# A change to a kernel

A Trainium2 kernel in raw Bass. Each change is traced through the code before it is run; then its result is given, and at the end why.

## The inputs

From the reference program:

~~~python
kernel_name = 'mk_sandwich_d2_jaxref_r8_f75e14'
~~~

The reference program's inputs, by name, type and shape:

~~~text
L0_attn_x: float32 [1, 2048, 256]
L0_attn_Wq: float32 [256, 2048]
L0_attn_Wk: float32 [256, 2048]
L0_attn_Wv: float32 [256, 2048]
L0_attn_Wo: float32 [2048, 256]
L0_attn_betas: float32 [1, 16, 1, 128]
L0_ffn_w_gate: float32 [1024, 256]
L0_ffn_w_up: float32 [1024, 256]
L0_ffn_w_down: float32 [256, 1024]
L1_attn_w_qkv: float32 [768, 256]
L1_attn_b_qkv: float32 [768]
L1_attn_w_out: float32 [256, 256]
L1_attn_b_out: float32 [256]
L1_ffn_gate_w: int32 [1024, 256]
L1_ffn_gate_scale: float32 [1024]
L1_ffn_up_w: int32 [1024, 256]
L1_ffn_up_scale: float32 [1024]
L1_ffn_down_w: int32 [256, 1024]
L1_ffn_down_scale: float32 [256]
~~~

## The kernel

This version passes the check below. Parts that the changes do not touch are left out, as marked.

~~~python
from contextlib import ExitStack
import concourse.bass as bass
from concourse import mybir
F32 = mybir.dt.float32
F32R = mybir.dt.float32r
BF16 = mybir.dt.bfloat16
I32 = mybir.dt.int32
ALU = mybir.AluOpType
ACT = mybir.ActivationFunctionType
AX_X = mybir.AxisListType.X
P = 128
D = 256
KD = D // P
T = 2048
TILES = T // P
CHUNK = 512
R = CHUNK // P
CHUNKS = T // CHUNK
# ... lines 19 to 21 left out
def reach(eng, sem, value):
    if isinstance(value, int) and value <= 0:
        return
    eng.wait_ge(sem, value)
def stand_alone(eng, passed):
    eng.sem_inc(passed, 1)
# ... lines 28 to 31 left out
def cols(n, width):
    return bass.ds(n * width, width)
class Mem:
# ... lines 35 to 42 left out
    def sb(self, name, shape, dt=F32):
        return self.ctx.enter_context(self.nc.sbuf_tensor(f"{self.phase}_{name}", shape, dt))
    def ps(self, name, shape, dt=F32):
        return self.ctx.enter_context(self.nc.psum_tensor(f"{self.phase}_{name}", shape, dt))
    def sem(self, name):
        self.sems.append(self.nc.alloc_semaphore(f"{self.phase}_{name}"))
        return self.sems[-1]
# ... lines 50 to 88 left out
    def __init__(self, m, core, name="turn"):
        self.core = core
        self.xn = m.sb(name + "_xn", [P, R, D])
        self.turned = m.ps(name + "_turned", [P, KD, CHUNK])
# ... lines 93 to 120 left out
        self.ident = m.sb("ident", [P, P])
    def hold_x(self, nc, ctx):
        self.x = Mem(nc, ctx, "core").sb("x", [P, TILES, D])
# ... lines 124 to 127 left out
def phase_input(nc, core, x_in):
    with ExitStack() as ctx:
# ... lines 130 to 141 left out
        def _(pool):
            pool.memset(core.ident[:], 0.0).then_inc(zeroed, 1)
            pool.wait_ge(zeroed, 1)
            pool.affine_select(out=core.ident[:], in_=core.ident[:], compare_op=ALU.not_equal, fill=1.0, base=0,
                               pattern=[[-1, P]], channel_multiplier=1).then_inc(ident_ready, 1)
# ... lines 147 to 170 left out
        self.core, self.bank_of = core, bank_of
# ... lines 172 to 190 left out
def phase_ffn(nc, core, name, w_gate, w_up, w_down, scales=None, out=None):
    ZERO_POINT = 128.0
    with ExitStack() as ctx:
# ... lines 194 to 221 left out
        stored = m.sem("stored")
# ... lines 223 to 230 left out
        for w, (src, hi, lo) in enumerate(((gate_src, gate_hi, gate_lo), (up_src, up_hi, up_lo))):
# ... lines 232 to 258 left out
        def _(pe):
# ... lines 260 to 273 left out
            def down(n, j):
# ... lines 275 to 277 left out
                for r in range(R):
                    at = slice(r * P, (r + 1) * P)
# ... lines 280 to 377 left out
HEADS = 16
DH = 128
SEG = 64
G = 4
# ... lines 382 to 390 left out
class Beat:
    def __init__(self, m, name, per=1):
        self.sem, self.per = m.sem(name), per
    def credit(self, eng):
        eng.sem_inc(self.sem, CREDIT)
    def at(self, n, m=None):
        return n * self.per + (CREDIT + (self.per if m is None else m))
    def wait(self, eng, n, m=None):
        eng.wait_ge(self.sem, self.at(n, m))
    def wait_alone(self, eng, passed, n, m=None):
        self.wait(eng, n, m)
        stand_alone(eng, passed)
    def wait_before(self, eng, n, back=1):
        eng.wait_ge(self.sem, n * self.per + (CREDIT + 1 - back))
def phase_memory_attention(nc, core, y_out, sigmoids, w_q, w_k, w_v, w_o, betas):
    with ExitStack() as ctx:
        m = Mem(nc, ctx, "mem")
        W = G * DH
# ... lines 409 to 426 left out
        probs = m.sb("probs", [P, G, P])
        row_max, neg_max = m.sb("row_max", [P, G]), m.sb("neg_max", [P, G])
        row_sum, inv_sum = m.sb("row_sum", [P, G]), m.sb("inv_sum", [P, G])
# ... lines 430 to 433 left out
        from_memory, weighted_memory, att = (m.sb(n, [P, W]) for n in ("from_memory", "weighted_memory", "att"))
# ... lines 435 to 438 left out
        out_ps = m.ps("out_ps", [P, W])
# ... lines 440 to 448 left out
        pool_passed, dve_passed = m.sem("pool_passed"), m.sem("dve_passed")
# ... lines 450 to 453 left out
        relued, exped = Beat(m, "relued", 4), Beat(m, "exped", 4)
# ... lines 455 to 458 left out
        max_ready, neg_ready = Beat(m, "max_ready"), Beat(m, "neg_ready")
# ... lines 460 to 469 left out
        KINDS = ("k", "q", "v", "k", "q", "v")
        EVEN, ODD = 0, 1
        Q_ROWS = {EVEN: slice(0, SEG), ODD: slice(SEG, P)}
        K_ROWS = {EVEN: slice(SEG, P), ODD: slice(0, SEG)}
# ... lines 474 to 476 left out
        class Pair:
            def __init__(self, g, i, b, p, kind):
# ... lines 479 to 481 left out
                ends = kind in ("switch", "last")
# ... lines 483 to 549 left out
        def _(pool):
            for s in (keyed, v_rest_ready, memory_weighted):
                s.credit(pool)
            def key_order(h, c, b, part):
                src, dst = ((core.xt_hi, keyed_hi[b]), (core.xt_lo, keyed_lo[b]))[part]
# ... lines 555 to 569 left out
            pool.affine_select(out=mask[:, 0:SEG], in_=mask[:, 0:SEG], compare_op=ALU.is_ge, fill=NEG, base=-SEG,
                               pattern=[[-1, SEG]], channel_multiplier=1).then_inc(mask_steps, 1)
            pool.affine_select(out=mask[:, SEG:P], in_=mask[:, SEG:P], compare_op=ALU.is_ge, fill=NEG, base=0,
                               pattern=[[-1, SEG]], channel_multiplier=1).then_inc(mask_steps, 1)
            pool.wait_ge(mask_steps, 3)
            pool.affine_select(out=mask[:, SEG:P], in_=mask[:, SEG:P], compare_op=ALU.is_ge, fill=NEG, base=SEG - 1,
                               pattern=[[0, SEG]], channel_multiplier=-1).then_inc(mask_steps, 1)
# ... lines 577 to 595 left out
        def _(pe):
            for s in (projected, scored, retrieved, updated, sigma_turned, probs_turned, att_turned, attended, y_ready):
                s.credit(pe)
            def unit(h, c, b, u):
# ... lines 600 to 608 left out
                kind, half = KINDS[u], u // 3
                w_h, w_l = hi["kqv".index(kind)], lo["kqv".index(kind)]
                if kind == "v":
                    at = slice(half * P, (half + 1) * P)
# ... lines 613 to 654 left out
            def update(n, seg):
# ... lines 656 to 658 left out
                rows = K_ROWS[seg]
# ... lines 660 to 729 left out
        def _(act):
# ... lines 731 to 737 left out
            def unit(h, b, u):
                projected.wait(act, h, u + 1)
                bank = proj_ps[:, u % 2, :]
                kind, half = KINDS[u], u // 3
# ... lines 742 to 745 left out
                dst = (k_t if kind == "k" else q_t)[b]
# ... lines 747 to 752 left out
            def retrieval(n, seg):
# ... lines 754 to 756 left out
                rows = Q_ROWS[seg]
                for h in range(G):
                    at = (h % 2) * (DH + 1)
# ... lines 760 to 777 left out
            for i in range(2):
                act.activation(o_hi[:, i * (HEADS // 2):(i + 1) * (HEADS // 2), :], raw_o[i], ACT.Copy).then_inc(o_hi_ready, 1)
            for u in range(UNITS):
                unit(0, 0, u)
            def pair(x):
# ... lines 783 to 789 left out
                act.activation(sigma_k[:], turn_ps[:], ACT.Copy).then_inc(sigma_k_ready.sem, 1)
# ... lines 791 to 806 left out
                act.activation(probs_t[:], turn_ps[:], ACT.Copy).then_inc(probs_t_ready.sem, 1)
# ... lines 808 to 814 left out
        def _(dve):
# ... lines 816 to 818 left out
            def split_weights(g, i):
                w_hi.wait(dve, g, i + 1)
                dve.tensor_tensor(lo[i][:], raw[i][:], hi[i][:].bitcast(F32), ALU.subtract).then_inc(w_lo.sem, 1)
            def unit(h, b, u):
                kind, half = KINDS[u], u // 3
# ... lines 824 to 826 left out
                exped.wait(dve, h, s + 1)
                heads = slice(2 * half, 2 * half + 2)
# ... lines 829 to 831 left out
                for seg in (EVEN, ODD):
                    to = 3 * seg if kind == "k" else 2 - seg
# ... lines 834 to 836 left out
                if kind == "k":
# ... lines 838 to 841 left out
                    dve.reduce_sum(z_step[b][:, heads, :, :].rearrange("p h t s -> p (h t) s"), keys,
                                   AX_X).then_inc(z_ready.sem, 1)
            def retrieval(x, seg):
                retrieved.wait(dve, x.n, seg + 1)
                dve.reciprocal(inv_den[:], read_ps[:, :, DH:2 * (DH + 1):DH + 1]).then_inc(den_ready.sem, 1)
                den_ready.wait(dve, x.n, seg + 1)
                rows = K_ROWS[seg]
                for h in range(G):
                    at = (h % 2) * (DH + 1)
# ... lines 851 to 857 left out
            def update(x, seg):
# ... lines 859 to 861 left out
                else:
                    dve.tensor_tensor(memory[:, :, 0:DH], memory[:, :, 0:DH], update_ps[:], ALU.subtract)
                    z = memory[:, :, DH]
                    dve.tensor_tensor(z, z, z_step[x.b][:, :, x.p, 1 - seg], ALU.add).then_inc(memory_ready.sem, 1)
            def score_max(n):
                scored.wait_alone(dve, dve_passed, n)
# ... lines 868 to 870 left out
                t.then_inc(max_ready.sem, 1)
                max_ready.wait(dve, n)
                dve.tensor_scalar(neg_max[:], row_max[:], -1.0, None, ALU.mult).then_inc(neg_ready.sem, 1)
# ... lines 874 to 882 left out
            def att_part(n, slot):
                att_hi_ready.wait(dve, n)
                columns = slice(slot * ROWS, (slot + 1) * ROWS)
                dve.tensor_tensor(att_lo[:, :, columns], turned_rows(), att_hi[:, :, columns].bitcast(F32),
                                  ALU.subtract).then_inc(att_lo_ready.sem, 1)
# ... lines 888 to 891 left out
            dve.tensor_scalar(beta_heads[:, 0, :], beta_heads[:, 0, :], 1.0, None, ALU.add).then_inc(beta_steps, 1)
            dve.wait_ge(beta_steps, 2)
            dve.reciprocal(beta_heads[:, 0, :], beta_heads[:, 0, :]).then_inc(beta_steps, 1)
            dve.wait_ge(beta_steps, 3)
            dve.tensor_scalar(beta_heads[:, 1, :], beta_heads[:, 0, :], -1.0, 1.0, ALU.mult, ALU.add).then_inc(beta_steps, 1)
            for i in range(2):
                dve.wait_ge(o_hi_ready, i + 1)
                part = slice(i * (HEADS // 2), (i + 1) * (HEADS // 2))
                dve.tensor_tensor(o_lo[:, part, :], raw_o[i], o_hi[:, part, :].bitcast(F32), ALU.subtract).then_inc(o_lo_ready, 1)
# ... lines 901 to 905 left out
            def pair(x):
# ... lines 907 to 925 left out
                dve.reciprocal(inv_sum[:], row_sum[:]).then_inc(inv_sum_ready.sem, 1)
# ... lines 927 to 932 left out
def phase_residual(nc, core, x_in, y_in, name):
    with ExitStack() as ctx:
# ... lines 935 to 941 left out
        def _(sp):
            for c in range(CHUNKS):
                for src, dst in ((y_in, y), (x_in[0], core.x)):
                    sp.dma_start(dst[:, c * R:(c + 1) * R, :],
                                 src[c * CHUNK:(c + 1) * CHUNK, :].rearrange("(a p) d -> p a d", p=P)).then_inc(loaded[c], 16)
        @block.vector
        def _(dve):
            def chunk(c):
# ... lines 950 to 955 left out
                dve.tensor_tensor(core.x_chunk(c), core.x_chunk(c), y_normed[:].rearrange("p a d -> p (a d)"),
                                  ALU.add).then_inc(x_updated, 1)
# ... lines 958 to 975 left out
H1 = 16
HD = 16
QB = (T // P)
TERMS = ((0, 0), (0, 1), (1, 0), (0, 2), (2, 0), (1, 1))
MAX_ROW = HD * len(TERMS)
STACK = MAX_ROW + 3
PARTS = 3
def phase_qkv(nc, core, values, w_qkv, b_qkv, q_parts, k_parts):
    NB = 3 * D // P
    QK = 4
    with ExitStack() as ctx:
        m = Mem(nc, ctx, "qkv")
        raw = m.sb("raw", [P, NB, D])
        w_hi, w_lo = m.sb("w_hi", [P, KD, NB * P], F32R), m.sb("w_lo", [P, KD, NB * P], F32R)
        bias = m.sb("bias", [P, NB])
        biased = m.sb("biased", [P, NB, CHUNK])
        rest = m.sb("rest", [P, QK, CHUNK])
        parts = m.sb("parts", [P, QK, PARTS, CHUNK], BF16)
        qkv_ps = m.ps("qkv_ps", [P, NB, CHUNK])
        v_ps = m.ps("v_ps", [P, 2, CHUNK])
        raw_loaded, bias_loaded = m.sem("raw_loaded"), m.sem("bias_loaded")
        projected, biased_ready = m.sem("projected"), m.sem("biased_ready")
# ... lines 998 to 1003 stand in the diff
        block = m.start()
        @block.sync
        def _(sp):
            sp.dma_start(raw[:], w_qkv.rearrange("(j p) n -> p j n", p=P)).then_inc(raw_loaded, 16)
            with nc.allow_non_contiguous_dma(reason="one bias per partition"):
                sp.dma_start(bias[:], b_qkv.rearrange("(j p) -> p j", p=P)).then_inc(bias_loaded, 16)
# ... lines 1010 to 1020 stand in the diff
            pe.wait_ge(turning.lo_ready, len(units))
            def turn_values(n, j):
                pe.wait_ge(biased_ready, NB * n + j + 1)
                reach(pe, v_copied, 2 * n + (j - QK) - 1)
                for r in range(R):
                    last = pe.transpose(v_ps[:, j - QK, r * P:(r + 1) * P], biased[:, j, r * P:(r + 1) * P], core.ident[:])
                last.then_inc(v_turned, 1)
            def chunk(n):
                for j in range(NB):
                    reach(pe, biased_ready, NB * n + j + 1 - NB)
                    for k in range(KD):
                        for i, (w, x) in enumerate(((w_hi, core.xt_hi), (w_hi, core.xt_lo), (w_lo, core.xt_hi))):
                            last = pe.matmul(qkv_ps[:, j, :], w[:, k, j * P:(j + 1) * P], x[:, k, cols(n, CHUNK)],
# ... lines 1034 to 1039 left out
        def _(dve):
            turning.dve(dve, units)
            dve.wait_ge(bias_loaded, 16)
            def chunk(n):
                for s in range(NB + 2):
                    if s < NB:
                        dve.wait_ge(projected, NB * n + s + 1)
                        if s < QK:
                            reach(dve, rest_ready, QK * n + s + 1 - QK)
                        else:
                            reach(dve, v_turned, 2 * n + (s - QK) + 1 - 2)
                        dve.tensor_scalar(biased[:, s, :], qkv_ps[:, s, :], bias[:, s:s + 1],
                                          HD ** -0.5 if s < 2 else 1.0, ALU.add, ALU.mult).then_inc(biased_ready, 1)
                    if 0 <= s - 1 < QK:
                        j = s - 1
                        dve.wait_ge(part0_ready, QK * n + j + 1)
                        dve.tensor_tensor(rest[:, j, :], biased[:, j, :], parts[:, j, 0, :], ALU.subtract).then_inc(rest_ready, 1)
                    if 0 <= s - 2 < QK:
                        j = s - 2
                        dve.wait_ge(part1_ready, QK * n + j + 1)
                        dve.tensor_tensor(parts[:, j, 2, :], rest[:, j, :], parts[:, j, 1, :], ALU.subtract).then_inc(part2_ready, 1)
            first_then_loop(dve, CHUNKS, chunk)
        @block.scalar
        def _(act):
            turning.act(act, units)
            def chunk(n):
# ... lines 1066 to 1072 stand in the diff
                        act.wait_ge(rest_ready, QK * n + j + 1)
                        act.activation(parts[:, j, 1, :], rest[:, j, :], ACT.Copy).then_inc(part1_ready, 1)
                for j in range(2):
                    act.wait_ge(v_turned, 2 * n + j + 1)
# ... lines 1077 to 1355 stand in the diff
        raw = m.sb("raw", [P, KD, D])
        w_hi, w_lo = m.sb("w_hi", [P, KD, D], F32R), m.sb("w_lo", [P, KD, D], F32R)
        bias = m.sb("bias", [P, D])
        att_hi, att_lo = m.sb("att_hi", [P, KD, CHUNK], F32R), m.sb("att_lo", [P, KD, CHUNK], F32R)
        y, y_normed = m.sb("y", [P, R, D]), m.sb("y_normed", [P, R, D])
        post, pre, turn = Stats(m, "post"), Stats(m, "pre"), Turn(m, core)
        att_ps, y_ps = m.ps("att_ps", [P, KD, CHUNK]), m.ps("y_ps", [P, R // 2, 2 * D])
        w_loaded, b_loaded = m.sem("w_loaded"), m.sem("b_loaded")
        att_chunk = m.sb("att_chunk", [P, R, D])
        att_staged, pool_passed = m.sem("att_staged"), m.sem("pool_passed")
# ... lines 1366 to 1371 left out
        def _(sp):
            sp.dma_start(raw[:], w_out.rearrange("(j p) n -> p j n", p=P)).then_inc(w_loaded, 16)
            sp.dma_start(bias[:], b_out.rearrange("(a n) -> a n", a=1).to_broadcast([P, D])).then_inc(b_loaded, 16)
        @block.tensor
        def _(pe):
            turning.pe(pe, units, lambda w: pe.wait_ge(w_loaded, 16))
            pe.wait_ge(turning.lo_ready, len(units))
            def chunk(c):
                reach(pe, att_lo_ready, KD * c)
                for k in range(KD):
                    for r in range(R):
                        last = pe.transpose(att_ps[:, k, r * P:(r + 1) * P], att_chunk[:, r, k * P:(k + 1) * P], core.ident[:])
# ... lines 1384 to 1386 left out
                for r in range(R):
                    at = slice(r * P, (r + 1) * P)
# ... lines 1389 to 1399 left out
        def _(pool):
            def chunk(c):
                reach(pool, att_turned, KD * c)
                stand_alone(pool, pool_passed)
                pool.tensor_copy(att_chunk[:], att[:, cols(c, R), :]).then_inc(att_staged, 1)
            first_then_loop(pool, CHUNKS, chunk)
        @block.scalar
        def _(act):
            turning.act(act, units)
            def chunk(c):
                reach(act, projected, c)
                for k in range(KD):
                    act.wait_ge(att_turned, KD * c + k + 1)
                    act.activation(att_hi[:, k, :], att_ps[:, k, :], ACT.Copy).then_inc(att_hi_ready, 1)
# ... lines 1414 to 1418 left out
        def _(dve):
            turning.dve(dve, units)
            dve.wait_ge(b_loaded, 16)
            def chunk(c):
                for k in range(KD):
                    dve.wait_ge(att_hi_ready, KD * c + k + 1)
                    dve.tensor_tensor(att_lo[:, k, :], att_ps[:, k, :], att_hi[:, k, :].bitcast(F32),
                                      ALU.subtract).then_inc(att_lo_ready, 1)
                dve.wait_ge(projected, c + 1)
                for r in range(R):
                    last = dve.tensor_tensor(y[:, r, :], y_ps[:, r // 2, (r % 2) * D:(r % 2 + 1) * D], bias[:], ALU.add)
# ... lines 1430 to 1435 left out
                dve.tensor_tensor(core.x_chunk(c), core.x_chunk(c), y_normed[:].rearrange("p a d -> p (a d)"),
                                  ALU.add).then_inc(x_updated, 1)
                dve.wait_ge(x_updated, c + 1)
                pre.dve_variance(dve, core.x_tile(c), c)
                pre.dve_rstd(dve, c)
                pre.dve_normalise(dve, lambda r: turn.xn[:, r, :], core.x_tile(c)).then_inc(turn.xn_ready, 1)
                turn.dve_lo(dve, c, c)
# ... lines 1443 to 1451 stand in the diff
        core = Core(nc, ctx)
        phase_input(nc, core, x)
        phase_memory_attention(nc, core, memory_att, sigmoids, w_q, w_k, w_v, w_o, betas)
        core.hold_x(nc, ctx)
        phase_residual(nc, core, x, memory_att, "res0")
        phase_ffn(nc, core, "ffn0", w_gate0, w_up0, w_down0)
# ... lines 1458 to 1464 stand in the diff
        "L0_ffn_w_gate", "L0_ffn_w_up", "L0_ffn_w_down",
        "L1_attn_w_qkv", "L1_attn_b_qkv", "L1_attn_w_out", "L1_attn_b_out",
        "L1_ffn_gate_w", "L1_ffn_gate_scale", "L1_ffn_up_w", "L1_ffn_up_scale", "L1_ffn_down_w", "L1_ffn_down_scale"]
def kernel(**inputs):
# ... lines 1469 to 1474 left out
    for name in _INS:
        a = np.ascontiguousarray(inputs[name])
        arrays[name] = a
        args.append(nc.dram_tensor(name, a.shape, mybir.dt.from_np(a.dtype), kind="ExternalInput").ap())
    out = nc.dram_tensor("out", (1, T, D), F32, kind="ExternalOutput").ap()
# ... lines 1480 to 1482 left out
~~~

## The check

Each version is built for the chip and then run in the instruction-level simulator with its race detector on. The run must end, and the outputs must be finite and agree with the reference within bounds. A version can fail by a data race, a semaphore race, a deadlock, NaN or inf, wrong values, a read of memory that it has not written, or a refusal by the build. The simulator fills memory that was never written with NaN and refuses most reads of bytes that still belong to an earlier tile.

## Change 1, to the kernel above

~~~diff
--- before.py
+++ after.py
@@ -998,6 +998,7 @@
         part0_ready, rest_ready, part1_ready, part2_ready = (m.sem(s) for s in ("part0_ready", "rest_ready", "part1_ready", "part2_ready"))
         stored = [m.sem(f"stored{j}") for j in range(QK)]
         v_turned, v_copied = m.sem("v_turned"), m.sem("v_copied")
+        STORES = (16 * PARTS, 16 * PARTS, 16, 16)
         turning = TurnWeights(m, core, lambda u: v_ps[:, u % 2, :])
         units = [([raw[:, j, k * P:(k + 1) * P] for j in range(j0, j0 + 3)], w_hi[:, k, j0 * P:(j0 + 3) * P],
                   w_lo[:, k, j0 * P:(j0 + 3) * P], 0) for k in range(KD) for j0 in (0, 3)]
@@ -1010,11 +1011,16 @@
             with sp.Fori(0, CHUNKS) as n:
                 for j in range(QK):
                     sp.wait_ge(part2_ready, QK * n + j + 1)
-                    dst = (q_parts, q_parts, k_parts, k_parts)[j]
-                    rows = slice((j % 2) * P, (j % 2 + 1) * P)
-                    sp.dma_start(dst[:, rows, cols(n, CHUNK)].rearrange("a p n -> p a n"), parts[:, j, :, :]).then_inc(stored[j], 16)
+                    if j < 2:
+                        heads = slice(j * (H1 // 2), (j + 1) * (H1 // 2))
+                        for part in range(PARTS):
+                            sp.dma_start(q_parts[part, :, bass.ds(n, 1), heads, :].rearrange("d c h n -> (c h) d n"),
+                                         parts[:, j, part, :]).then_inc(stored[j], 16)
+                    else:
+                        rows = slice((j % 2) * P, (j % 2 + 1) * P)
+                        sp.dma_start(k_parts[:, rows, cols(n, CHUNK)].rearrange("a p n -> p a n"), parts[:, j, :, :]).then_inc(stored[j], 16)
             for j in range(QK):
-                sp.wait_ge(stored[j], 16 * CHUNKS)
+                sp.wait_ge(stored[j], STORES[j] * CHUNKS)
         @block.tensor
         def _(pe):
             turning.pe(pe, units, lambda w: pe.wait_ge(raw_loaded, 16))
@@ -1066,7 +1072,7 @@
                 for s in range(QK + 1):
                     if s < QK:
                         act.wait_ge(biased_ready, NB * n + s + 1)
-                        reach(act, stored[s], 16 * n)
+                        reach(act, stored[s], STORES[s] * n)
                         act.activation(parts[:, s, 0, :], biased[:, s, :], ACT.Copy).then_inc(part0_ready, 1)
                     if s > 0:
                         j = s - 1
@@ -1077,279 +1083,240 @@
                     act.activation(values[:, cols(n, R), j * P:(j + 1) * P], v_ps[:, j, :].rearrange("p (a d) -> p a d", a=R),
                                    ACT.Copy).then_inc(v_copied, 1)
             first_then_loop(act, CHUNKS, chunk)
-def phase_attention(nc, core, att, values, q_parts, k_parts, max_parts):
+def phase_attention(nc, core, att, values, q_parts, k_parts):
     GROUPS1 = H1 // G
     with ExitStack() as ctx:
         m = Mem(nc, ctx, "att")
-        q_stack = m.sb("q_stack", [P, 2, G, T], BF16)
+        q_stack = m.sb("q_stack", [P, 2, CHUNKS, G, CHUNK], BF16)
         k_stack = m.sb("k_stack", [P, 2, G, T], BF16)
-        v_ones = m.sb("v_ones", [P, QB, G, 2 * HD])
+        v_ones = m.sb("v_ones", [P, 2, QB, G, 2 * HD])
         probs = m.sb("probs", [P, 2, 2, 2, CHUNK])
         causal = m.sb("causal", [P, P])
         masked = m.sb("masked", [P, 2, P])
-        maxima = m.sb("maxima", [P, G, QB, 5])
-        neg_max, row_max = m.sb("neg_max", [P, G * QB]), m.sb("row_max", [P, G * QB])
-        max_rest = m.sb("max_rest", [G * QB, 2, P])
-        max_split = m.sb("max_split", [G * QB, PARTS, P], BF16)
+        maxima = m.sb("maxima", [P, CHUNKS, G * R, 5])
+        neg_max, row_max = m.sb("neg_max", [P, G * R]), m.sb("row_max", [P, G * R])
+        max_rest = m.sb("max_rest", [G * R, 2, P])
+        max_split = m.sb("max_split", [G * R, PARTS, P], BF16)
         out_t = m.sb("out_t", [P, CHUNK])
         inv_sum = m.sb("inv_sum", [P, R, G])
         keyed_ps = m.ps("keyed_ps", [P, 2, 2, CHUNK])
         rows_ps = m.ps("rows_ps", [P, 2, CHUNK])
         out_ps = m.ps("out_ps", [P, CHUNK])
         misc_ps = m.ps("misc_ps", [P, CHUNK])
-        E_STEPS = [(c, kb) for c in range(CHUNKS) for kb in range(R * (c + 1))]
-        M_STEPS = [(c, r, kc) for c in range(CHUNKS) for r in range(R) for kc in range(c + 1)]
-        NS = len(E_STEPS)
-        N_DIAGONAL = CHUNKS * R
-        assert len(M_STEPS) == NS
-        stacks_loaded = Beat(m, "stacks_loaded", 16 * 2 * len(TERMS))
-        max_loaded = Beat(m, "max_loaded", 16)
-        max_stored = Beat(m, "max_stored", 16)
-        v_ones_ready = Beat(m, "v_ones_ready")
-        rows_scored, rows_reduced = Beat(m, "rows_scored", NS * G), Beat(m, "rows_reduced", NS * G)
-        max_ready, neg_max_ready, max_turned = Beat(m, "max_ready"), Beat(m, "neg_max_ready"), Beat(m, "max_turned")
-        split_steps, max_split_ready = Beat(m, "split_steps", 4), Beat(m, "max_split_ready")
-        keyed_scored, exped = Beat(m, "keyed_scored", NS * 2), Beat(m, "exped", NS * 2)
-        triangled = Beat(m, "triangled", N_DIAGONAL * 2)
-        weighted = Beat(m, "weighted", NS)
-        out_copied, out_turned, inv_ready, out_ready = (Beat(m, s, CHUNKS) for s in ("out_copied", "out_turned", "inv_ready", "out_ready"))
+        E_STEPS = [(g, c, kb) for g in range(GROUPS1) for c in range(CHUNKS) for kb in range(R * (c + 1))]
+        M_STEPS = [(g, c, r, kc) for g in range(GROUPS1) for c in range(CHUNKS) for r in range(R) for kc in range(c + 1)]
+        STEPS = len(E_STEPS)
+        assert len(M_STEPS) == STEPS
+        OF_GROUP = STEPS // GROUPS1
+        LEAD = OF_GROUP // 2
+        TURNS = STEPS + LEAD + 4
+        ends = [s for s in range(STEPS) if s + 1 == STEPS or E_STEPS[s][:2] != E_STEPS[s + 1][:2]]
+        diagonals = [s for s, (g, c, kb) in enumerate(E_STEPS) if kb >= R * c]
+        misc_uses = [[(what, ends.index(s)) for what, s in (("max", t - 1), ("out", t - 2 - LEAD)) if s in ends]
+                     for t in range(TURNS)]
+        uses_before = [sum(len(u) for u in misc_uses[:t]) for t in range(TURNS)]
+        stacks_loaded = [m.sem(f"stacks_loaded{i}") for i in range(2)]
+        STACKS = 16 * 2 * len(TERMS)
+        max_loaded = m.sem("max_loaded")
+        v_ones_ready = m.sem("v_ones_ready")
+        rows_scored, rows_reduced = m.sem("rows_scored"), m.sem("rows_reduced")
+        max_ready, neg_max_ready, max_turned = m.sem("max_ready"), m.sem("neg_max_ready"), m.sem("max_turned")
+        split_steps, max_split_ready = m.sem("split_steps"), m.sem("max_split_ready")
+        keyed_scored, exped = m.sem("keyed_scored"), m.sem("exped")
+        triangled = m.sem("triangled")
+        weighted = m.sem("weighted")
+        out_copied, out_turned, inv_ready, out_ready = (m.sem(s) for s in ("out_copied", "out_turned", "inv_ready", "out_ready"))
+        misc_read = m.sem("misc_read")
         prepared, ones_rows = m.sem("prepared"), m.sem("ones_rows")
-        pool_passed, dve_passed, pe_passed = m.sem("pool_passed"), m.sem("dve_passed"), m.sem("pe_passed")
-        slot = lambda g: g % 2
         block = m.start()
-        def passes(eng, prologue, group):
-            prologue(0)
-            with eng.Fori(0, GROUPS1 - 1) as g:
-                group(g, False)
-            group(GROUPS1 - 1, True)
+        def off_of(s):
+            g, c, kb = E_STEPS[s]
+            return max(0, kb - R * c) * P
         @block.sync
         def _(sp):
-            stacks_loaded.credit(sp), max_loaded.credit(sp), max_stored.credit(sp)
             def load_stacks(g):
-                if not (isinstance(g, int) and g == 0):
-                    weighted.wait_before(sp, g - 1)
-                for stack, src, which in ((q_stack, q_parts, 0), (k_stack, k_parts, 1)):
-                    for t, term in enumerate(TERMS):
-                        rows = src[term[which], cols(g, G * HD), :].rearrange("(h d) n -> d h n", d=HD)
-                        sp.dma_start(stack[t * HD:(t + 1) * HD, bass.ds(slot(g), 1), :, :].rearrange("d a h n -> d (a h) n"),
-                                     rows).then_inc(stacks_loaded.sem, 16)
-            def move_max(g):
-                max_split_ready.wait(sp, g)
-                sp.dma_start(max_parts.rearrange("a r n -> r a n"), max_split[:]).then_inc(max_stored.sem, 16)
-                max_stored.wait(sp, g)
-                sp.dma_start(q_stack[MAX_ROW:STACK, bass.ds(slot(g), 1), :, :].rearrange("d a h n -> d (a h n)"),
-                             max_parts.rearrange("a r n -> a (r n)")).then_inc(max_loaded.sem, 16)
-            def prologue(g):
-                load_stacks(0)
-                move_max(0)
-            def group(g, last):
-                if not last:
+                for t, (q_part, k_part) in enumerate(TERMS):
+                    at = slice(t * HD, (t + 1) * HD)
+                    sp.dma_start(q_stack[at, g % 2, :, :, :].rearrange("d c h n -> d c (h n)"),
+                                 q_parts[q_part, :, :, g * G:(g + 1) * G, :].rearrange("d c h n -> d c (h n)")
+                                 ).then_inc(stacks_loaded[g % 2], 16)
+                    sp.dma_start(k_stack[at, g % 2, :, :],
+                                 k_parts[k_part, g * G * HD:(g + 1) * G * HD, :].rearrange("(h d) n -> d h n", d=HD)
+                                 ).then_inc(stacks_loaded[g % 2], 16)
+            load_stacks(0)
+            load_stacks(1)
+            for k, end in enumerate(ends):
+                g, c, kb = E_STEPS[end]
+                sp.wait_ge(max_split_ready, k + 1)
+                for part in range(PARTS):
+                    sp.dma_start(q_stack[MAX_ROW + part:MAX_ROW + part + 1, g % 2, c, :, :].rearrange("a h n -> a (h n)"),
+                                 max_split[:, part, :]).then_inc(max_loaded, 16)
+                if c == 1 and g >= 1 and g + 1 < GROUPS1:
+                    sp.wait_ge(weighted, OF_GROUP * g)
                     load_stacks(g + 1)
-                    move_max(g + 1)
-            passes(sp, prologue, group)
+            sp.wait_ge(max_loaded, 16 * PARTS * len(ends))
         @block.gpsimd
         def _(pool):
-            v_ones_ready.credit(pool), triangled.credit(pool)
             pool.memset(k_stack[MAX_ROW:P, :, :, :], 1.0).then_inc(ones_rows, 1)
             pool.wait_ge(ones_rows, 1)
             pool.memset(causal[:], 0.0).then_inc(prepared, 1)
-            pool.memset(v_ones[:], 0.0).then_inc(prepared, 1)
             pool.memset(maxima[:], NEG).then_inc(prepared, 1)
-            pool.wait_ge(prepared, 3)
+            pool.wait_ge(prepared, 2)
             pool.affine_select(out=causal[:], in_=causal[:], compare_op=ALU.is_ge, fill=NEG, base=0,
                                pattern=[[-1, P]], channel_multiplier=1).then_inc(prepared, 1)
-            pool.memset(v_ones[:, :, :, HD:HD + 1], 1.0).then_inc(prepared, 1)
+            pool.memset(v_ones[:], 0.0).then_inc(prepared, 1)
+            pool.wait_ge(prepared, 4)
+            pool.memset(v_ones[:, :, :, :, HD:HD + 1], 1.0).then_inc(prepared, 1)
             pool.wait_ge(prepared, 5)
-            def group(g):
-                weighted.wait_before(pool, g)
-                stand_alone(pool, pool_passed)
-                pool.tensor_copy(v_ones[:, :, :, 0:HD], values[:, :, cols(g, G * HD)].rearrange("p b (h d) -> p b h d", d=HD)
-                                 ).then_inc(v_ones_ready.sem, 1)
-                d = 0
-                for s, (c, kb) in enumerate(E_STEPS):
-                    r = kb - R * c
-                    if r < 0:
-                        continue
-                    for hp in range(2):
-                        exped.wait_alone(pool, pool_passed, g, 2 * s + hp + 1)
-                        block_ = probs[:, s % 2, hp, :, r * P:(r + 1) * P]
-                        pool.affine_select(out=block_, in_=block_, compare_op=ALU.is_ge, fill=0.0, base=0,
-                                           pattern=[[0, 2], [1, P]], channel_multiplier=-1).then_inc(triangled.sem, 1)
-            with pool.Fori(0, GROUPS1) as g:
-                group(g)
+            def gather_values(g):
+                reach(pool, weighted, OF_GROUP * (g - 1))
+                pool.tensor_copy(v_ones[:, g % 2, :, :, 0:HD],
+                                 values[:, :, g * G * HD:(g + 1) * G * HD].rearrange("p b (h d) -> p b h d", d=HD)
+                                 ).then_inc(v_ones_ready, 1)
+            gather_values(0)
+            gather_values(1)
+            for s in diagonals:
+                g, c, kb = E_STEPS[s]
+                if g >= 1 and g + 1 < GROUPS1 and (c, kb) == (1, R):
+                    gather_values(g + 1)
+                for hp in range(2):
+                    pool.wait_ge(exped, 2 * s + hp + 1)
+                    block_ = probs[:, s % 2, hp, :, off_of(s):off_of(s) + P]
+                    pool.affine_select(out=block_, in_=block_, compare_op=ALU.is_ge, fill=0.0, base=0,
+                                       pattern=[[0, 2], [1, P]], channel_multiplier=-1).then_inc(triangled, 1)
         @block.tensor
         def _(pe):
-            for s in (rows_scored, max_turned, keyed_scored, weighted, out_turned):
-                s.credit(pe)
             pe.wait_ge(ones_rows, 1)
-            def stack_at(stack, rows, g, h, at, size):
-                return stack[0:rows, bass.ds(slot(g), 1), h, at:at + size].rearrange("k a n -> k (a n)")
-            def row_scores(g, s):
-                c, r, kc = M_STEPS[s]
+            def row_scores(s, heads):
+                if s >= STEPS:
+                    return
+                g, c, r, kc = M_STEPS[s]
+                if s % OF_GROUP == 0 and heads.start == 0:
+                    pe.wait_ge(stacks_loaded[g % 2], STACKS * (g // 2 + 1))
                 width = CHUNK if kc < c else (r + 1) * P
+                for h in heads:
+                    reach(pe, rows_reduced, G * s + h - 1)
+                    pe.matmul(rows_ps[:, h % 2, 0:width], q_stack[0:MAX_ROW, g % 2, c, h, r * P:(r + 1) * P],
+                              k_stack[0:MAX_ROW, g % 2, h, kc * CHUNK:kc * CHUNK + width], start=True, stop=True).then_inc(rows_scored, 1)
+            def key_scores(s, hp):
+                if not 0 <= s < STEPS:
+                    return
+                g, c, kb = E_STEPS[s]
+                if kb == 0 and hp == 0:
+                    pe.wait_ge(max_loaded, 16 * PARTS * (CHUNKS * g + c + 1))
+                reach(pe, exped, 2 * (s - 1) + hp + 1)
+                for a in range(2):
+                    h = 2 * hp + a
+                    last = pe.matmul(keyed_ps[:, hp, a, off_of(s):CHUNK], k_stack[0:STACK, g % 2, h, kb * P:(kb + 1) * P],
+                                     q_stack[0:STACK, g % 2, c, h, off_of(s):CHUNK], start=True, stop=True)
+                last.then_inc(keyed_scored, 1)
+            def weigh(s):
+                if not 0 <= s < STEPS:
+                    return
+                g, c, kb = E_STEPS[s]
+                pe.wait_ge(exped, 2 * s + 2)
+                if s in diagonals:
+                    pe.wait_ge(triangled, 2 * diagonals.index(s) + 2)
+                if kb == 0:
+                    reach(pe, out_copied, CHUNKS * g + c)
+                    pe.wait_ge(v_ones_ready, g + 1)
                 for h in range(G):
-                    rows_reduced.wait_before(pe, g, 0 - (G * s + h) + 2)
-                    pe.matmul(rows_ps[:, h % 2, 0:width], stack_at(q_stack, MAX_ROW, g, h, (R * c + r) * P, P),
-                              stack_at(k_stack, MAX_ROW, g, h, kc * CHUNK, width), start=True, stop=True).then_inc(rows_scored.sem, 1)
-            def turn_max(g):
-                neg_max_ready.wait(pe, g)
-                out_turned_free(g)
-                stand_alone(pe, pe_passed)
-                pe.transpose(misc_ps[0:G * QB, 0:P], neg_max[:], core.ident[:]).then_inc(max_turned.sem, 1)
-            def out_turned_free(g):
-                out_ready.wait_before(pe, g)
-            def key_scores(g, s):
-                c, kb = E_STEPS[s]
-                off = max(0, kb - R * c) * P
-                for hp in range(2):
-                    exped.wait_before(pe, g, 2 - (2 * s + hp))
-                    for a in range(2):
-                        last = pe.matmul(keyed_ps[:, hp, a, off:CHUNK], stack_at(k_stack, STACK, g, 2 * hp + a, kb * P, P),
-                                         stack_at(q_stack, STACK, g, 2 * hp + a, c * CHUNK + off, CHUNK - off),
-                                         start=True, stop=True)
-                    last.then_inc(keyed_scored.sem, 1)
-            def weigh(g, s, d):
-                c, kb = E_STEPS[s]
-                off = max(0, kb - R * c) * P
-                exped.wait(pe, g, 2 * s + 2)
-                if kb >= R * c:
-                    triangled.wait(pe, g, 2 * (R * c + kb - R * c) + 2)
-                if kb == 0:
-                    out_copied.wait_before(pe, g, 1 - c)
-                for h in range(G):
-                    last = pe.matmul(out_ps[2 * HD * h:2 * HD * (h + 1), off:CHUNK], v_ones[:, kb, h, :],
-                                     probs[:, s % 2, h // 2, h % 2, off:CHUNK], start=(kb == 0), stop=(kb == R * (c + 1) - 1),
+                    last = pe.matmul(out_ps[2 * HD * h:2 * HD * (h + 1), off_of(s):CHUNK], v_ones[:, g % 2, kb, h, :],
+                                     probs[:, s % 2, h // 2, h % 2, off_of(s):CHUNK], start=(kb == 0), stop=(kb == R * (c + 1) - 1),
                                      tile_position=(0, 2 * HD * h))
-                last.then_inc(weighted.sem, 1)
-            def turn_out(g, c):
-                out_copied.wait(pe, g, c + 1)
-                out_ready.wait_before(pe, g, 1 - c)
-                if c == 0:
-                    split_steps.wait(pe, g)
+                last.then_inc(weighted, 1)
+            def turn_max(k):
+                pe.wait_ge(neg_max_ready, k + 1)
+                pe.transpose(misc_ps[0:G * R, 0:P], neg_max[:], core.ident[:]).then_inc(max_turned, 1)
+            def turn_out(k):
+                pe.wait_ge(out_copied, k + 1)
                 for r in range(R):
                     last = pe.transpose(misc_ps[:, r * P:(r + 1) * P], out_t[:, r * P:(r + 1) * P], core.ident[:])
-                last.then_inc(out_turned.sem, 1)
-            def prologue(g):
-                stacks_loaded.wait(pe, 0)
-                for s in range(NS):
-                    row_scores(0, s)
-                turn_max(0)
-            def group(g, last):
-                v_ones_ready.wait(pe, g)
-                max_loaded.wait(pe, g)
-                if not last:
-                    stacks_loaded.wait(pe, g + 1)
-                pending = None
-                for s, (c, kb) in enumerate(E_STEPS):
-                    key_scores(g, s)
-                    if not last:
-                        row_scores(g + 1, s)
-                    if s > 0:
-                        weigh(g, s - 1, None)
-                    if pending is not None and kb == 1:
-                        turn_out(g, pending)
-                        pending = None
-                    if kb == R * (c + 1) - 1:
-                        pending = c
-                weigh(g, NS - 1, None)
-                turn_out(g, CHUNKS - 1)
-                if not last:
-                    turn_max(g + 1)
-            passes(pe, prologue, group)
+                last.then_inc(out_turned, 1)
+            for t in range(TURNS):
+                e = t - LEAD
+                key_scores(e, 0)
+                row_scores(t, range(0, 1))
+                key_scores(e, 1)
+                row_scores(t, range(1, 3))
+                weigh(e - 1)
+                row_scores(t, range(3, 4))
+                for i, (what, k) in enumerate(misc_uses[t]):
+                    reach(pe, misc_read, uses_before[t] + i)
+                    turn_max(k) if what == "max" else turn_out(k)
         @block.scalar
         def _(act):
-            exped.credit(act), out_copied.credit(act)
-            def copy_out(g, c):
-                weighted.wait(act, g, sum(R * (x + 1) for x in range(c + 1)))
-                out_turned.wait_before(act, g, 1 - c)
-                act.activation(out_t[:], out_ps[:], ACT.Copy).then_inc(out_copied.sem, 1)
-            def group(g):
-                pending = None
-                for s, (c, kb) in enumerate(E_STEPS):
-                    off = max(0, kb - R * c) * P
+            for s in range(STEPS + 2):
+                if s < STEPS:
+                    off = off_of(s)
                     for hp in range(2):
-                        keyed_scored.wait(act, g, 2 * s + hp + 1)
+                        act.wait_ge(keyed_scored, 2 * s + hp + 1)
                         if hp == 0:
-                            weighted.wait_before(act, g, 2 - s)
+                            reach(act, weighted, s - 1)
                         act.activation(probs[:, s % 2, hp, :, off:CHUNK], keyed_ps[:, hp, :, off:CHUNK],
-                                       ACT.Exp).then_inc(exped.sem, 1)
-                    if pending is not None:
-                        copy_out(g, pending)
-                        pending = None
-                    if kb == R * (c + 1) - 1:
-                        pending = c
-                copy_out(g, CHUNKS - 1)
-            with act.Fori(0, GROUPS1) as g:
-                group(g)
+                                       ACT.Exp).then_inc(exped, 1)
+                if s - 1 in ends:
+                    k = ends.index(s - 1)
+                    act.wait_ge(weighted, s)
+                    reach(act, out_turned, k)
+                    act.activation(out_t[:], out_ps[:], ACT.Copy).then_inc(out_copied, 1)
         @block.vector
         def _(dve):
-            for s in (rows_reduced, max_ready, neg_max_ready, split_steps, max_split_ready, inv_ready, out_ready):
-                s.credit(dve)
-            dve.wait_ge(prepared, 5)
-            def reduce_rows(g, s):
-                c, r, kc = M_STEPS[s]
+            dve.wait_ge(prepared, 3)
+            def reduce_rows(s):
+                g, c, r, kc = M_STEPS[s]
                 for h in range(G):
-                    rows_scored.wait(dve, g, G * s + h + 1)
-                    if kc == c and r == 0:
-                        stand_alone(dve, dve_passed)
-                    ps, to = rows_ps[:, h % 2, :], maxima[:, h, R * c + r, :]
+                    dve.wait_ge(rows_scored, G * s + h + 1)
+                    ps, to = rows_ps[:, h % 2, :], maxima[:, c, h * R + r, :]
                     if kc < c:
-                        last = dve.reduce_max(to[:, kc:kc + 1], ps, AX_X)
+                        last = dve.reduce_max(to[:, kc + 1:kc + 2], ps, AX_X)
                     else:
                         if r > 0:
-                            dve.reduce_max(to[:, kc:kc + 1], ps[:, 0:r * P], AX_X)
+                            dve.reduce_max(to[:, kc + 1:kc + 2], ps[:, 0:r * P], AX_X)
                         last = dve.tensor_tensor_reduce(masked[:, h % 2, :], ps[:, r * P:(r + 1) * P], causal[:], 1.0, NEG,
-                                                        ALU.add, ALU.max, to[:, 4:5])
-                    last.then_inc(rows_reduced.sem, 1)
-            def finish_max(g):
-                rows_reduced.wait(dve, g)
-                dve.reduce_max(row_max[:], maxima[:].rearrange("p h b s -> p (h b) s"), AX_X).then_inc(max_ready.sem, 1)
-                max_ready.wait(dve, g)
-                dve.tensor_scalar(neg_max[:], row_max[:], -1.0, None, ALU.mult).then_inc(neg_max_ready.sem, 1)
-            def split_max(g):
-                max_turned.wait(dve, g)
-                max_stored.wait_before(dve, g, 16 - 15)
-                turned = misc_ps[0:G * QB, 0:P]
-                dve.tensor_copy(max_split[:, 0, :], turned).then_inc(split_steps.sem, 1)
-                split_steps.wait(dve, g, 1)
-                dve.tensor_tensor(max_rest[:, 0, :], turned, max_split[:, 0, :], ALU.subtract).then_inc(split_steps.sem, 1)
-                split_steps.wait(dve, g, 2)
-                dve.tensor_copy(max_split[:, 1, :], max_rest[:, 0, :]).then_inc(split_steps.sem, 1)
-                split_steps.wait(dve, g, 3)
-                dve.tensor_tensor(max_rest[:, 1, :], max_rest[:, 0, :], max_split[:, 1, :], ALU.subtract).then_inc(split_steps.sem, 1)
-                split_steps.wait(dve, g, 4)
-                dve.tensor_copy(max_split[:, 2, :], max_rest[:, 1, :]).then_inc(max_split_ready.sem, 1)
-            def divide(g, c):
-                out_turned.wait(dve, g, c + 1)
+                                                        ALU.add, ALU.max, to[:, 0:1])
+                    last.then_inc(rows_reduced, 1)
+            def finish_max(s):
+                k, c = ends.index(s), M_STEPS[s][1]
+                dve.wait_ge(rows_reduced, G * (s + 1))
+                dve.reduce_max(row_max[:], maxima[:, c, :, 0:c + 2], AX_X).then_inc(max_ready, 1)
+                dve.wait_ge(max_ready, k + 1)
+                dve.tensor_scalar(neg_max[:], row_max[:], -1.0, None, ALU.mult).then_inc(neg_max_ready, 1)
+            def split_max(k):
+                STEPS_OF = 4
+                dve.wait_ge(max_turned, k + 1)
+                reach(dve, max_loaded, 16 * PARTS * k)
+                turned = misc_ps[0:G * R, 0:P]
+                dve.tensor_copy(max_split[:, 0, :], turned).then_inc(split_steps, 1)
+                dve.wait_ge(split_steps, STEPS_OF * k + 1)
+                dve.tensor_tensor(max_rest[:, 0, :], turned, max_split[:, 0, :], ALU.subtract).then_inc(split_steps, 1)
+                dve.wait_ge(split_steps, STEPS_OF * k + 2)
+                dve.tensor_copy(max_split[:, 1, :], max_rest[:, 0, :]).then_inc(split_steps, 1)
+                dve.wait_ge(split_steps, STEPS_OF * k + 3)
+                dve.tensor_tensor(max_rest[:, 1, :], max_rest[:, 0, :], max_split[:, 1, :], ALU.subtract).then_inc(split_steps, 1)
+                dve.wait_ge(split_steps, STEPS_OF * k + 4)
+                dve.tensor_copy(max_split[:, 2, :], max_rest[:, 1, :]).then_inc(max_split_ready, 1)
+                dve.wait_ge(max_split_ready, k + 1)
+            def divide(k):
+                g, c, kb = E_STEPS[ends[k]]
+                dve.wait_ge(out_turned, k + 1)
                 turned = misc_ps[:].rearrange("p (r h d) -> p r h d", r=R, h=G)
-                dve.reciprocal(inv_sum[:], turned[:, :, :, HD]).then_inc(inv_ready.sem, 1)
-                inv_ready.wait(dve, g, c + 1)
+                dve.reciprocal(inv_sum[:], turned[:, :, :, HD]).then_inc(inv_ready, 1)
+                dve.wait_ge(inv_ready, k + 1)
                 for r in range(R):
-                    out = att[:, R * c + r, cols(g, G * HD)].rearrange("p (h d) -> p h d", h=G)
+                    out = att[:, R * c + r, g * G * HD:(g + 1) * G * HD].rearrange("p (h d) -> p h d", h=G)
                     last = dve.tensor_tensor(out, turned[:, r, :, 0:HD],
                                              inv_sum[:, r, :].unsqueeze(2).to_broadcast([P, G, HD]), ALU.mult)
-                last.then_inc(out_ready.sem, 1)
-            def prologue(g):
-                for s in range(NS):
-                    reduce_rows(0, s)
-                finish_max(0)
-                split_max(0)
-            def group(g, last):
-                pending = None
-                for s, (c, kb) in enumerate(E_STEPS):
-                    if not last:
-                        reduce_rows(g + 1, s)
-                    if pending is not None and kb == 3:
-                        divide(g, pending)
-                        pending = None
-                    if kb == R * (c + 1) - 1:
-                        pending = c
-                if not last:
-                    finish_max(g + 1)
-                divide(g, CHUNKS - 1)
-                if not last:
-                    split_max(g + 1)
-            passes(dve, prologue, group)
+                last.then_inc(out_ready, 1)
+                dve.wait_ge(out_ready, k + 1)
+            for t in range(TURNS + 1):
+                if t < STEPS:
+                    reduce_rows(t)
+                    if t in ends:
+                        finish_max(t)
+                for what, k in misc_uses[t - 1] if t > 0 else ():
+                    split_max(k) if what == "max" else divide(k)
+                    dve.sem_inc(misc_read, 1)
 def phase_attention_out(nc, core, att, w_out, b_out):
     with ExitStack() as ctx:
         m = Mem(nc, ctx, "out")
@@ -1443,9 +1410,8 @@
             first_then_loop(dve, CHUNKS, chunk)
 def build(nc, x, w_q, w_k, w_v, w_o, betas, w_gate0, w_up0, w_down0, w_qkv, b_qkv, w_out, b_out,
           w_gate1, gate_scale, w_up1, up_scale, w_down1, down_scale, out):
-    q_parts = nc.dram_tensor("q_parts", [PARTS, D, T], BF16, kind="Internal").ap()
+    q_parts = nc.dram_tensor("q_parts", [PARTS, HD, CHUNKS, H1, CHUNK], BF16, kind="Internal").ap()
     k_parts = nc.dram_tensor("k_parts", [PARTS, D, T], BF16, kind="Internal").ap()
-    max_parts = nc.dram_tensor("max_parts", [PARTS, G * QB, P], BF16, kind="Internal").ap()
     memory_att = nc.dram_tensor("memory_att", [T, D], F32, kind="Internal").ap()
     sigmoids = nc.dram_tensor("sigmoids", [HEADS, 2, DH], F32, kind="Internal").ap()
     with ExitStack() as ctx:
@@ -1458,7 +1424,7 @@
         mixed = ctx.enter_context(nc.sbuf_tensor("mixed", [P, TILES, D], F32))
         with nc.sbuf_tensor("values", [P, TILES, D], F32) as values:
             phase_qkv(nc, core, values, w_qkv, b_qkv, q_parts, k_parts)
-            phase_attention(nc, core, mixed, values, q_parts, k_parts, max_parts)
+            phase_attention(nc, core, mixed, values, q_parts, k_parts)
         phase_attention_out(nc, core, mixed, w_out, b_out)
         phase_ffn(nc, core, "ffn1", w_gate1, w_up1, w_down1, scales=(gate_scale, up_scale, down_scale), out=out)
 _INS = ["L0_attn_x", "L0_attn_Wq", "L0_attn_Wk", "L0_attn_Wv", "L0_attn_Wo", "L0_attn_betas",
~~~

### Trace

1. Hunks, in order.
- 998: `STORES = (48, 48, 16, 16)` in value.
- 1011: q stores become three DMAs per (n, j) into the 5-D `q_parts`; k stores stay single; the last waits use `STORES[j]`.
- 1066: ACT reuse wait on `stored[s]`.
- 1077: `phase_attention` is unrolled over 4 groups. `q_stack` becomes `[P,2,CHUNKS,G,CHUNK]`, `v_ones` gets two slots, `maxima` is per chunk, the maximum goes SBUF to SBUF without `max_parts`, `misc_read` is new, and Beats and `stand_alone` are gone.
- 1443/1458: `q_parts` shape, `max_parts` dropped.

2. Does the q store keep element order? Source `parts[:, j, part, :]` is [128,512], with partition = head*16+d inside half j. Destination `rearrange("d c h n -> (c h) d n")` is [8,16,512], iterated head, d, n. That is the same flat order over 65,536 elements. The ranks differ, and the builder's rule for that is not printed; the Trainium skill's DMA page describes DMAs whose two sides split their dims differently, so differing dims alone are not a hardware fault. The partition is dim 0 on the SBUF side as written. This remains a small build risk.

3. Are the stores counted? For j=0 each chunk adds 3*16=48; ACT at n=1 waits 48, at n=3 waits 144; SP ends on 192. The DMAs of n+1 need `part2_ready`, which follows ACT's own wait, so no later increment can fill an earlier total. The k side stays at 16 per chunk, ending on 64.

4. Sizes. PSUM: `keyed_ps` 4 banks, `rows_ps` 2, `out_ps` 1, `misc_ps` 1, still 8. SBUF grows by 8 KiB (`v_ones`); the stacks keep 32 KiB each. The phase's own tensors come to about 103 KiB, beside x, mixed, values at 16 KiB each and probably 32 KiB of xt; the allocation of xt is left out, but the sum is near 184 KiB, far from 208.

5. Schedule numbers: OF_GROUP = 4+8+12+16 = 40, STEPS 160, LEAD 20, TURNS 184. Ends mod 40: 3, 11, 23, 39. M_STEPS has R*(c+1) entries per chunk, so the ends coincide for rows and keys. A max use falls at t=end+1, an out use at t=end+22. A shared turn needs ends differing by 21 mod 40: 3, 11, 23, 39 give none. The last out use is t=181, inside 184; DVE runs to t=184 and indexes `misc_uses[183]`.

6. Stack loads: can SP deadlock? At end (1,1), k=5, s=51, SP issues the max DMAs and then waits `weighted` >= 40. PE weighs step 39 at t=60. Key chunk (1,1) starts at e=44, t=64, and its DMAs preceded SP's block. Max (1,2) is turned at t=64, after SP is released. Group 2 rows start at t=80 and wait `stacks_loaded[0]` >= 384. Group 3 repeats this 40 turns later. For c=3, the maximum is turned at t=40g+40 and its keys start at t=40g+44. No cycle.

7. Is slot 0 free when load 2 overwrites it? Its readers, row and key matmuls of group 0, precede weigh 39 in PE order, and matmuls complete in program order by the Trainium skill's TensorE page. `weighted` >= 40 closes it. The max rows 96..98 are rewritten only after rows of that group, which wait for that load.

8. Max path. Row maxima land at `maxima[:, c, h*R+r]`: slot 0 is the diagonal, 1..c the earlier chunks, c+1 the left part. For r=0 slot c+1 keeps NEG from the memset, covered by `prepared` >= 3. The third increment is the affine_select's, and Pool completes its queue in order, so the following `v_ones` memset cannot arrive first. The reduction over 0:c+2 reads only written cells. The transposed [16,128] goes to a [1,2048] row: flat h, r, n equals h, CHUNK. The order is right.

9. Can `max_loaded` be met by mixed increments? `split_max(k)` waits 48k before overwriting `max_split`, and SP's next three DMAs follow that split. PE waits 48(k+1), a full total with nothing further in flight until it is reached. k=0, 7, 15 give 48, 384, 768; SP's closing wait is 768.

10. `misc_ps`. PE waits `misc_read` >= number of earlier uses. `dve.sem_inc(misc_read, 1)` is a sequencer step, so could it run ahead of the reads? `dve.wait_ge(max_split_ready, k + 1)` and `dve.wait_ge(out_ready, k + 1)` stand directly before it and close that, the earlier reads of `divide` completing before its `last`. DVE at iteration t+1 first reduces rows t+1, which PE emits only after passing use t; that use needs only an older DVE read and `neg_max_ready` from iteration t-1. No cycle.

11. Double buffers.
- `rows_ps`: row i waits for i-1 reductions, so row i-2 has been read.
- `keyed_ps`: s=1, hp=0 waits `exped` >= 1; s=80, hp=1 waits 160. Each is the previous use of that pair of banks.
- `probs`: exp s waits `weighted` >= s-1, hence weigh s-2; the Pool triangle of s-2 precedes that weigh through `triangled`.
- `neg_max`: rewritten at least four turns later, after `max_turned` was waited in `split_max`.

12. `out_ps`. ACT at s=end+1 does its exps, waits `weighted` >= end+1, then copies. PE issues keys end+1 before weigh end in turn end+21, so ACT can advance. Weigh end+1 (kb=0) waits `out_copied` >= 4g+c, so the bank is not rewritten during the copy. `out_t` is protected by `reach(act, out_turned, k)`. ACT reaches s=160 for end 159.

13. `v_ones`. Gather g+1 occurs at s=40g+8 with `weighted` >= 40g, after group g-1 left that slot. The first two gathers follow `prepared` >= 5; PE waits `v_ones_ready` >= g+1. The memset of column HD has 4 free dims, within the 4-D layout of the SBUF page.

14. Removed `stand_alone`: with r=0, `tensor_tensor_reduce` now directly follows a wait, where formerly a separate increment stood between. The waits are now constants, and `pool.wait_ge(zeroed, 1)` before an affine_select has that form. Whether the reduce can carry a wait is not shown, nor does the Trainium skill say. This is a second residual risk, not a traced failure.

15. Weighing. The riskiest new access is the DMA of `max_split` into live `q_stack` rows, closed by `pe.wait_ge(max_loaded, 16 * PARTS * (CHUNKS * g + c + 1))` with `reach(dve, max_loaded, 16 * PARTS * k)`. No race, cycle or wrong index was found. What remains is a refusal over unequal DMA shapes or a wait on the reduce. A pass is forecast.

Verdict before the run: it passes the check (chance of passing: 80 in 100).

### Result

The version passed the check.

## Why change 1 passed

A near version deadlocked:

~~~text
DeadlockException: Deadlock detected!
simulate(): machine quiescent with 30 timeline(s) still parked — deadlock:
  core 0 I-18414: parked on SemWait { wait: SyncWait { sync_type: semaphore, id: 126, ant_name: Some("att_max_split_ready"), wait_mode: sem_ge_imm, wait_value: Some(8), wait_reg: None }, receive_overhead_ns: 0 }
  core 0 I-18593: parked on SemWait { wait: SyncWait { sync_type: semaphore, id: 128, ant_name: Some("att_exped"), wait_mode: sem_ge_imm, wait_value: Some(122), wait_reg: None }, receive_overhead_ns: 35 }
[cut]
~~~

From that version to this one:

~~~diff
--- before.py
+++ after.py
@@ -1152,5 +1152,5 @@
                     sp.dma_start(q_stack[MAX_ROW + part:MAX_ROW + part + 1, g % 2, c, :, :].rearrange("a h n -> a (h n)"),
                                  max_split[:, part, :]).then_inc(max_loaded, 16)
-                if c == CHUNKS - 1 and g >= 1 and g + 1 < GROUPS1:
+                if c == 1 and g >= 1 and g + 1 < GROUPS1:
                     sp.wait_ge(weighted, OF_GROUP * g)
                     load_stacks(g + 1)
~~~

The easiest place to break was where SP issues `load_stacks(g + 1)`. PE opens a group's rows with `pe.wait_ge(stacks_loaded[g % 2], STACKS * (g // 2 + 1))`; for group 2 that is t=80 and 384. The line `if c == 1 and g >= 1 and g + 1 < GROUPS1:` puts this load after maximum k=5 (end s=51, turned at t=52). It then waits only for `weighted` >= 40, met at t=60, well before t=80.

The near version tested `c == CHUNKS - 1`, so SP first had to meet `sp.wait_ge(max_split_ready, k + 1)` with k=7, the 8 in the message. That eighth split needs `turn_max(7)`, which PE issues at the end of turn 80, behind `row_scores(80, ...)`, which waits for group 2's stacks. SP waits for PE and PE for SP.

The `att_exped` >= 122 wait fits: `key_scores(60, 1)` stands behind the blocked row product, so exp s=60, hp=1 never runs. The parked waiter is likely Pool's triangle of s=60, a diagonal; the message does not name the engine, and PE's own line is cut. The argument takes each engine's instructions in the order of the code.

On a chip. No chip run of this version is shown, and a pass in the simulator leaves that open.

The trace in hindsight. The forecast was right. Step 6 decided it: it asked whether SP can deadlock and set SP's release by weigh 39 at t=60 against the rows of group 2 at t=80 and their wait for 384, which is 2 × 192. The near version moved that release behind the end of turn 80, past the rows that need the load. Step 15 gave the riskiest place to the `max_split` DMA instead, though the load's position was the more fragile.

The words "needs only" in step 10 are too narrow: a use by `turn_out` also waits for `out_copied` from ACT, which step 12 shows can advance. The pass settles, for this check, the doubts left open as guesses: the differing DMA ranks of step 2 and the wait carried by the reduce of step 14. Step 4 rested on a left-out line for xt; its sum raised no refusal.

To carry over. When loads for a later group are issued from a queue that also waits on per-chunk results, check that no wait in front of the load needs work that the consumer issues after its own wait for that load.
